# A change to a kernel

A Trainium2 kernel in raw Bass. Each change is traced through the code before it is run; then its result is given, and at the end why.

## The inputs

From the reference program:

~~~python
kernel_name = 'mk_flamingo_gated_d2_seqx_r4_1937d4'
~~~

The reference program's inputs, by name, type and shape:

~~~text
x: float32 [16, 256, 256]
ctx_1024: float32 [16, 77, 256]
mask_1x1xSxS2_fk0: float32 [1, 1, 256, 77]
mask_BxS2_bf0: bool [16, 77]
g_xattn: float32 [2]
g_ffn: float32 [2]
L0_xattn_Wq: float32 [256, 256]
L0_xattn_bq: float32 [256]
L0_xattn_Wk: float32 [256, 256]
L0_xattn_bk: float32 [256]
L0_xattn_Wv: float32 [256, 256]
L0_xattn_bv: float32 [256]
L0_xattn_Wp: float32 [256, 256]
L0_xattn_bp: float32 [256]
L0_ffn_gate_w: float32 [8, 256]
L0_ffn_w1: float32 [8, 256, 256]
L0_ffn_b1: float32 [8, 256]
L0_ffn_w2: float32 [8, 256, 256]
L0_ffn_b2: float32 [8, 256]
L0_ffn_w3: float32 [8, 256, 256]
L0_ffn_b3: float32 [8, 256]
L0_ffn_sw1: float32 [256, 256]
L0_ffn_sb1: float32 [256]
L0_ffn_sw2: float32 [256, 256]
L0_ffn_sb2: float32 [256]
L0_ffn_sw3: float32 [256, 256]
L0_ffn_sb3: float32 [256]
L1_xattn_Wq: float32 [256, 256]
L1_xattn_bq: float32 [256]
L1_xattn_Wk: float32 [256, 256]
L1_xattn_bk: float32 [256]
L1_xattn_Wv: float32 [256, 256]
L1_xattn_bv: float32 [256]
L1_xattn_Wo: float32 [256, 256]
L1_xattn_bo: float32 [256]
L1_xattn_ln1_g: float32 [256]
L1_xattn_ln1_b: float32 [256]
L1_xattn_W1: float32 [256, 1024]
L1_xattn_b1: float32 [1024]
L1_xattn_W2: float32 [1024, 256]
L1_xattn_b2: float32 [256]
L1_xattn_ln2_g: float32 [256]
L1_xattn_ln2_b: float32 [256]
L1_ffn_ln1_g: float32 [256]
L1_ffn_ln1_b: float32 [256]
L1_ffn_w1: float32 [1024, 256]
L1_ffn_b1: float32 [1024]
L1_ffn_ln2_g: float32 [1024]
L1_ffn_ln2_b: float32 [1024]
L1_ffn_w2: float32 [256, 1024]
L1_ffn_b2: float32 [256]
~~~

## The kernel

This version passes the check below. Parts that the changes do not touch are left out, as marked.

~~~python
import numpy as np
from contextlib import ExitStack
import concourse.bass as bass
from concourse import mybir
from concourse.alu_op_type import AluOpType as ALU
F32 = mybir.dt.float32
F32R = mybir.dt.float32r
U8 = mybir.dt.uint8
U32 = mybir.dt.uint32
I32 = mybir.dt.int32
ACT = mybir.ActivationFunctionType
AX = mybir.AxisListType
P = 128
BATCH, SEQ, DIM = 16, 256, 256
# ... lines 15 to 29 left out
HID = 1024
HC = HID // P
EPS = 1e-5
MASKED = -1e30
MATRIX = KC * DIM
# ... lines 35 to 40 left out
SORTED = 2 * TILES + EXPERTS
GROUP = 6
GROUPS = SORTED // GROUP
ZERO_TILES = SORTED // BATCH
FFN_COLS = 2 * KC * HID
FFN_CHUNK = FFN_COLS // BATCH
TER_COLS = KC * HID
# ... lines 48 to 75 left out
class Block:
    def __init__(self, n, parity, half, base=0):
        self.n, self.z, self.half, self.base = n, parity, half, base
        self.count = n + base
    def next(self):
        return Block(self.n + 1, 1 - self.z, self.half + self.z, self.base)
    def last(self):
        return Block(self.n - 1, 1 - self.z, self.half - (1 - self.z), self.base)
def paired_blocks(engine, count, body, base=0, reach=1):
    body(Block(0, 0, 0, base), False, reach)
    with engine.Fori(0, (count - 1 - reach) // 2) as i:
        body(Block(2 * i + 1, 1, i, base), True, reach)
        body(Block(2 * i + 2, 0, i + 1, base), True, reach)
    for n in range(count - reach, count):
        body(Block(n, n % 2, n // 2, base), True, count - 1 - n)
def lay_out(i):
# ... lines 92 to 106 left out
    arrays = {
# ... lines 108 to 112 left out
        "wa1": np.stack([flat(i[f"L1_xattn_W{n}"]) for n in "qkvo"], 1),
# ... lines 114 to 131 left out
def flamingo_kernel(nc, d, out):
# ... lines 133 to 137 left out
    with root:
        def sb(scope, name, shape, dt=F32):
            return scope.enter_context(nc.sbuf_tensor("s_" + name, shape, dt))
# ... lines 141 to 164 left out
        class AttentionSignals:
# ... lines 166 to 168 left out
            w_in = [sem(f"a_w_in{i}") for i in range(4)]
# ... lines 170 to 176 left out
            v_ones = sem("a_v_ones")
# ... lines 178 to 188 left out
            x_split = sem("a_x_split")
# ... lines 190 to 209 left out
            y_ps = sem("a_y_ps")
# ... lines 211 to 214 left out
        class Attention(AttentionSignals):
            def __init__(self, stage, scope, sums=None, w_raw=None):
                self.stage = stage
                self.base = BATCH * stage
                n = f"a{stage}_"
                two = range(2)
                self.w_raw = w_raw if stage else sb(scope, n + "w_raw", [P, 4, MATRIX])
# ... lines 222 to 227 left out
                self.bq, self.bk = COL_BQ[stage], COL_BK[stage]
# ... lines 229 to 255 left out
                if stage == 0:
                    self.mask_raw = sb(scope, n + "mask_raw", [P, BT, CTXP])
                    self.mask = sb(scope, n + "mask", [P, BT, CTXP], F32R)
                    self.ident = sb(scope, n + "ident", [P, P], F32R)
                else:
# ... lines 261 to 264 left out
                    self.mask_raw = late_sums[:, 0:BATCH * CTXP].rearrange("p (b n) -> p b n", n=CTXP)
# ... lines 266 to 273 left out
        def attention_on_vector(dve, a, z_kept, next_stats=None, next_norm=None):
            def mix(b, s):
# ... lines 276 to 287 left out
            def ln_stats(b):
                if a.stage == 0:
# ... lines 290 to 299 left out
            def ln_apply(b):
                dve.wait_ge(a.ln_rstd, b.count + 1)
                after(dve, a.xt_ps, b.count)
                if a.stage == 1:
# ... lines 304 to 308 left out
            def x_residue(b):
                dve.wait_ge(a.x_round, b.count + 1)
                dve.tensor_tensor(a.x_lo[:].rearrange("p k n -> p (k n)"), a.misc,
                                  a.x_hi[:].bitcast(F32).rearrange("p k n -> p (k n)"),
                                  ALU.subtract).then_inc(a.x_split, 1)
# ... lines 314 to 359 left out
            def residual(b):
                dve.wait_ge(a.y_ps, b.count + 1)
                y = a.misc.rearrange("p (t c) -> p t c", t=BT)
                if a.stage == 0:
# ... lines 364 to 371 left out
            dve.wait_ge(a.small_in, 32 * (a.stage + 1))
            first = Block(0, 0, 0, a.base)
            second = first.next()
            if a.stage == 1:
                for s in range(2):
                    mix(first, s)
# ... lines 378 to 383 left out
            if a.stage == 1:
                for s in range(2):
                    mix(second, s)
            ln_stats(second)
            ln_aggregate(second)
            def body(b, behind, ahead):
                mixing = ahead > 1 and a.stage == 1
# ... lines 391 to 406 left out
                if mixing:
                    mix(b.next().next(), 0)
                if behind:
                    o_residue(b.last())
                if mixing:
                    mix(b.next().next(), 1)
# ... lines 413 to 423 left out
            paired_blocks(dve, BATCH, body, a.base, 3)
# ... lines 425 to 433 left out
        def attention_on_scalar(act, a):
# ... lines 435 to 475 left out
            paired_blocks(act, BATCH, body, a.base)
# ... lines 477 to 486 left out
        def attention_on_tensor(pe, a):
# ... lines 488 to 506 left out
            def queries(b):
                pe.wait_ge(a.x_split, b.count + 1)
# ... lines 509 to 513 left out
            def score(b, j):
# ... lines 515 to 521 left out
                for c in range(2):
# ... lines 523 to 526 left out
                    if a.stage == 0:
# ... lines 528 to 562 left out
            def project(b, ahead):
                pe.wait_ge(a.o_split, b.count + 1)
                if ahead:
                    pe.wait_ge(a.q_split, b.count + 3)
                else:
                    pe.wait_ge(a.y_done, b.count + 1)
                for t in range(BT):
                    ps = a.misc[:, t * DIM:(t + 1) * DIM]
                    product(pe, ps, [(a.o_hi[:, k, t * P:(t + 1) * P], a.o_lo[:, k, t * P:(t + 1) * P],
                                      a.w_hi[:, WP, k, :], a.w_lo[:, WP, k, :]) for k in range(KC)], stop=False)
                    pe.matmul(ps, ones_r[0:1, :], a.bias_hi[:], start=False, stop=False)
                    last = pe.matmul(ps, ones_r[0:1, :], a.bias_lo[:], start=False, stop=True)
                last.then_inc(a.y_ps, 1)
# ... lines 576 to 582 stand in the diff
            transpose_x(first)
            queries(first)
            def body(b, behind, ahead):
                score(b, 0)
                if behind:
                    weigh_values(b.last(), 2)
                    transpose_prob(b.last(), 3)
                score(b, 1)
                if ahead:
                    keys_values(b.next())
                if behind:
                    weigh_values(b.last(), 3)
# ... lines 595 to 609 left out
            paired_blocks(pe, BATCH, body, a.base)
# ... lines 611 to 616 left out
        def attention_on_gpsimd(pool, a, z_kept, side_job):
# ... lines 618 to 644 left out
                        last = pool.tensor_tensor(kd[b.z][:, m], part[:, m, :].unsqueeze(1).broadcast_to([P, HPC, CTXP]),
                                                  hm, ALU.mult)
                last.then_inc(a.kd_done, 1)
            def slots_of(b):
                after(pool, a.mixed, 2 * b.n)
                pool.tensor_copy(a.slot[b.z][:], slots[:, bass.ds(BT * b.n, BT), :]).then_inc(a.slot_copied, 1)
                pool.wait_ge(a.slot_copied, b.n + 1)
            def fetch(b):
                for t in range(BT):
                    for s in range(2):
                        pool.indirect_dma_start(a.rows[:, t, s, :], None, d["sorted_y"],
                                                bass.IndirectOffsetOnAxis(ap=a.slot[b.z][:, t, s:s + 1], axis=0)).then_inc(a.rows_in[b.z], 16)
# ... lines 657 to 662 stand in the diff
                pool.memset(a.pairs[z][:], 0.0)
                pool.memset(a.v_diagonal[z][:], 0.0).then_inc(a.v_ones, 1)
            split_context(first)
            if a.stage == 1:
                slots_of(first.next())
            inverse_std(first)
            if a.stage == 1:
                fetch(first.next())
                keep_query(first)
            diagonal_keys(first)
            split_context(first.next())
            def body(b, behind, ahead):
                if ahead > 1 and a.stage == 1:
# ... lines 676 to 678 left out
                if ahead > 1 and a.stage == 1:
                    fetch(b.next().next())
                if ahead:
                    diagonal_keys(b.next())
                    if a.stage == 1:
# ... lines 684 to 687 left out
            paired_blocks(pool, BATCH, body, a.base, 3)
        class TokenSignals:
# ... lines 690 to 695 left out
            x_split = sem("t_x_split")
        class Mixture(TokenSignals):
            def __init__(self, scope):
# ... lines 699 to 750 left out
                self.tile_out = [sem(f"m_tile_out{z}") for z in two]
# ... lines 752 to 770 left out
                self.up_done = sem("m_up_done")
# ... lines 772 to 776 left out
                self.y_ps = sem("m_y_ps")
# ... lines 778 to 782 left out
        SHARED = BATCH
        AHEAD = 2
        final_group = Block(GROUPS - 1, 1, (GROUPS - 2) // 2)
# ... lines 786 to 793 left out
        def mixture_on_sync(sp, m):
            sp.wait_ge(a0.y_done, BATCH + 1)
            sp.wait_ge(side_split, EARLY_CHUNKS)
            for dst, name in ((m.gate[:].rearrange("p k e -> p (k e)"), "gate_w"), (m.bias[:], "moe_b"),
                              (m.number[:], "tile_numbers"), (m.row_of[:], "row_of")):
                sp.dma_start(dst, d[name]).then_inc(m.small_in, 16)
            def load_late(b, behind, ahead):
                after(sp, m.late_split, b.n - 1)
                sp.dma_start(m.raw[b.z][:], d["moe_w"][:, bass.ds((EARLY_CHUNKS + b.n) * MOE_CHUNK, MOE_CHUNK)]
# ... lines 803 to 805 left out
            with sp.Fori(1, LATE_CHUNKS // 2) as i:
                load_late(Block(2 * i, 0, i), True, True)
                load_late(Block(2 * i + 1, 1, i), True, True)
            load_late(Block(LATE_CHUNKS - 1, 0, LATE_CHUNKS // 2), True, False)
            sp.wait_ge(m.scattered, 16 * 2 * TILES)
            sorted_x, sorted_y = (d[n].rearrange("(t p) c -> p t c", p=P) for n in ("sorted_x", "sorted_y"))
            def load(g):
                after(sp, m.t_ps, SHARED + GROUP * (g.n - 1))
                sp.dma_start(m.tile_x[g.z], sorted_x[:, bass.ds(GROUP * g.n, GROUP), :]).then_inc(m.tile_in[g.z], 16)
            def store(g):
                sp.wait_ge(m.y_done, SHARED + GROUP * (g.n + 1))
# ... lines 817 to 822 stand in the diff
                if behind:
                    store(g.last())
            paired_blocks(sp, GROUPS, body)
            store(Block(GROUPS - 1, 1, (GROUPS - 2) // 2))
        def mixture_on_gpsimd(pool, m):
            pool.wait_ge(a0.y_done, BATCH + 1)
            for e in range(EXPERTS):
                last = pool.memset(m.rank[:, e:e + 1], float(EXPERTS - e))
            last.then_inc(m.const_done, 1)
            pool.memset(m.restart[:], 1.0).then_inc(m.const_done, 1)
            pool.memset(m.earlier[:], 1.0).then_inc(m.const_done, 1)
# ... lines 834 to 854 left out
            paired_blocks(pool, MB, body)
# ... lines 856 to 863 left out
            pool.wait_ge(m.up_done, SHARED)
            pool.wait_ge(m.slots_done, 2)
            def choose(g, behind, ahead):
                for j in range(GROUP):
                    n = GROUP * g.n + j
                    after(pool, m.y_ps, SHARED + n - CHOICES + 1)
                    column = m.chosen[:, bass.ds(n, 1)].broadcast_to([BIAS_ROWS, P])
                    pool.tensor_tensor(m.choice_of(g, j), column, ones[0:BIAS_ROWS, :], ALU.mult).then_inc(m.chosen_done, 1)
            paired_blocks(pool, GROUPS, choose)
        def mixture_on_scalar(act, m):
            act.wait_ge(a0.y_done, BATCH + 1)
            act.wait_ge(m.small_in, 64)
            act.activation(m.bias_parts[:], m.bias[:], ACT.Copy).then_inc(m.small_round, 1)
            def norm_copied(b, behind, ahead):
                act.wait_ge(m.xt_ps, b.n + 1)
                after(act, m.logits_ps, b.n - 1)
                act.activation(m.h[b.z][:], m.norm_bank[b.z], ACT.Copy).then_inc(m.x_round, 1)
            paired_blocks(act, BATCH, norm_copied)
            act.wait_ge(m.logits_read, 1)
            act.activation(m.p, m.p, ACT.Exp).then_inc(m.gate_exp, 1)
            def shared_rounded(b):
                act.wait_ge(m.t_ps, b.n + 1)
# ... lines 886 to 898 stand in the diff
            paired_blocks(act, BATCH, shared)
            def x_rounded(g, j):
                act.wait_ge(m.t_ps, SHARED + GROUP * g.n + j + 1)
                act.activation(m.x_hi[j % 2][:, :, 0:P], m.xt_bank[:, :, 0:P], ACT.Copy).then_inc(m.t_round, 1)
            def activate(g, j):
                act.wait_ge(m.up_done, SHARED + GROUP * g.n + j + 1)
                act.activation(m.h[j % 2][:, 0], m.tile_up_ps[:, j % 2, 0:DIM], ACT.Silu).then_inc(m.silu_done, 1)
            def h_rounded(g, j):
                act.wait_ge(m.ht_ps, GROUP * g.n + j + 1)
                act.activation(m.h_hi[j % 2][:, :, 0:P], m.ht_bank, ACT.Copy).then_inc(m.h_round, 1)
            def output(g, j):
                act.wait_ge(m.y_ps, SHARED + GROUP * g.n + j + 1)
# ... lines 911 to 917 stand in the diff
            def tiles_of(g, behind, ahead):
                for j in range(GROUP):
                    activate(g, j)
                    at(g, j - 1, behind, ahead, h_rounded)
                    at(g, j + AHEAD, behind, ahead, x_rounded)
                    at(g, j - 2, behind, ahead, output)
            paired_blocks(act, GROUPS, tiles_of)
            h_rounded(final_group, GROUP - 1)
            output(final_group, GROUP - 2)
            output(final_group, GROUP - 1)
        def mixture_on_vector(dve, m):
# ... lines 929 to 955 left out
            paired_blocks(dve, MB, norm)
            def shared_residue(b):
                dve.wait_ge(m.t_round, b.n + 1)
                dve.tensor_tensor(m.x_lo[b.z][:], m.xt_bank, m.x_hi[b.z][:].bitcast(F32),
                                  ALU.subtract).then_inc(m.x_split, 1)
# ... lines 961 to 987 left out
            shared_residue(first)
# ... lines 989 to 1005 left out
            step(dve.tensor_tensor_scan(m.ends[:], ones[:, 0:EXPERTS], m.tiles_of[:], 0.0, ALU.mult, ALU.add))
            step(dve.tensor_tensor(m.starts[:], m.ends[:], m.tiles_of[:], ALU.subtract))
            step(dve.tensor_scalar(m.starts[:], m.starts[:], float(P), None, ALU.mult))
            step(dve.tensor_tensor(m.place, m.count, m.total_ps, ALU.subtract))
            step(dve.tensor_tensor(m.place, m.place, m.rank_ps, ALU.add))
            step(dve.tensor_tensor(m.place, m.place, m.starts[:].unsqueeze(2).broadcast_to([P, EXPERTS, TILES]), ALU.add))
            place = m.place.rearrange("p e t -> p t e")
            for s in range(2):
                step(dve.tensor_tensor(m.rest, place, m.pick[s].bitcast(F32), ALU.mult))
                step(dve.tensor_reduce(m.top[:, :, 0], m.rest, AX.X, ALU.add))
                last = dve.tensor_copy(slots[:, :, s:s + 1], m.top[:])
# ... lines 1017 to 1027 stand in the diff
                                  ALU.add).then_inc(m.slots_done, 1)
            def add(b):
                dve.wait_ge(m.y_ps, b.n + 1)
# ... lines 1031 to 1051 stand in the diff
                                  ALU.subtract).then_inc(m.t_split, 1)
            def h_residue(g, j):
                dve.wait_ge(m.h_round, SHARED + GROUP * g.n + j + 1)
                dve.tensor_tensor(m.h_lo[j % 2][:, :, 0:P], m.ht_bank, m.h_hi[j % 2][:, :, 0:P].bitcast(F32),
                                  ALU.subtract).then_inc(m.h_split, 1)
            def gate(g, j):
                dve.wait_ge(m.silu_done, SHARED + GROUP * g.n + j + 1)
                h = m.h[j % 2][:, 0]
# ... lines 1060 to 1065 stand in the diff
                    at(g, j - 1, behind, ahead, h_residue)
                    at(g, j + AHEAD, behind, ahead, x_residue)
            paired_blocks(dve, GROUPS, tiles_of)
            h_residue(final_group, GROUP - 1)
        def mixture_on_tensor(pe, m):
            def every_block(body):
                for n in range(BATCH):
                    body(Block(n, n % 2, n // 2), n > 0, n < BATCH - 1)
            def transpose_normed(b, bank):
                tokens = m.xn[:, BT * b.n:BT * (b.n + 1), :]
                for k in range(KC):
                    for t in range(BT):
# ... lines 1078 to 1096 left out
            def shared_transposed(b):
                transpose_normed(b, m.xt_bank).then_inc(m.t_ps, 1)
# ... lines 1099 to 1102 left out
                pe.matmul(m.total_ps, ones_r[:], both, start=True, stop=True).then_inc(m.ranks_ps, 1)
            shared_transposed(Block(0, 0, 0))
            up_w = [m.chunk(k) for k in range(KC)]
            down_w = [w.rearrange("p (k c) -> p k c", k=KC) for w in m.chunk(KC)]
            def shared_down(b):
                pe.wait_ge(m.h_split, b.n + 1)
                after(pe, m.y_done, b.n)
                for t in range(BT):
                    part = slice(t * P, (t + 1) * P)
                    product(pe, m.y_ps_bank[:, t], [(m.h_hi[b.z][:, k, part], m.h_lo[b.z][:, k, part], down_w[0][:, k], down_w[1][:, k])
                                                    for k in range(KC)], stop=False)
                    last = pe.matmul(m.y_ps_bank[:, t], m.shared_choice[:], m.bias_parts[:, 2 * DIM:], start=False, stop=True)
# ... lines 1115 to 1120 stand in the diff
                        part = slice(g * DIM + o * P, g * DIM + (o + 1) * P)
# ... lines 1122 to 1136 stand in the diff
                after(pe, m.t_split, GROUP * g.n + j)
                for k in range(KC):
                    last = pe.transpose(m.xt_bank[:, k, 0:P], m.tile_x[g.z][:, j, k * P:(k + 1) * P], ident[:])
                last.then_inc(m.t_ps, 1)
            def weights(g, j):
                return pe.value_load(m.expert[0:1, bass.ds(GROUP * g.n + j, 1)], min_val=EXPERT_COLS,
                                     max_val=EXPERTS * EXPERT_COLS)
            def part(at, n):
                return m.w[:, bass.ds(at + n * MOE_CHUNK, MOE_CHUNK)]
            def up(g, j, w):
                n = GROUP * g.n + j
                pe.wait_ge(m.chosen_done, n + 1)
# ... lines 1149 to 1151 left out
                product(pe, ps, [(m.x_hi[j % 2][:, k, 0:P], m.x_lo[j % 2][:, k, 0:P], part(w, 2 * k), part(w, 2 * k + 1))
                                 for k in range(KC)], start=False).then_inc(m.up_done, 1)
            def transpose_h(g, j):
                n = GROUP * g.n + j
                pe.wait_ge(m.gated, SHARED + n + 1)
                pe.wait_ge(m.h_split, SHARED + n)
                for k in range(KC):
                    last = pe.transpose(m.ht_bank[:, k], m.h[j % 2][:, 0, k * P:(k + 1) * P], ident[:])
                last.then_inc(m.ht_ps, 1)
            def down(g, j, w):
                n = GROUP * g.n + j
                hi, lo = (part(w, 2 * KC + n).rearrange("p (k c) -> p k c", k=KC) for n in range(2))
                pe.wait_ge(m.h_split, SHARED + n + 1)
                pe.wait_ge(m.y_done, SHARED + n)
# ... lines 1166 to 1175 stand in the diff
                    offset[j] = weights(g, j)
                    up(g, j, offset[j])
                    at(g, j - 1, behind, ahead, transpose_h)
                    at(g, j + AHEAD, behind, ahead, transpose_x)
                    at(g, j - 2, behind, ahead, lambda group, tile: down(group, tile, offset[j - 2]))
            paired_blocks(pe, GROUPS, tiles_of)
            transpose_h(final_group, GROUP - 1)
            for j in (GROUP - 2, GROUP - 1):
                down(final_group, j, weights(final_group, j))
        class ParameterSignals(TokenSignals):
            small_in = sem("p_small_in")
            bias_round = sem("p_bias_round")
            bias_split = sem("p_bias_split")
        class FeedForward(ParameterSignals):
            def __init__(self, scope, w_raw):
# ... lines 1191 to 1195 left out
                self.x1 = [w_raw[:, KC * z:KC * (z + 1)].rearrange("p i (k c) -> p (i k) c", k=KC) for z in range(2)]
# ... lines 1197 to 1201 left out
                self.y_sum = sem("f_y_sum")
# ... lines 1203 to 1209 left out
                self.x_done = sem("f_x_done")
                self.x1_scaled = sem("f_x1_scaled")
                self.up_done = sem("f_up_done")
# ... lines 1213 to 1215 left out
                self.y_ps = sem("f_y_ps")
# ... lines 1217 to 1234 left out
        def ffn_on_scalar(act, f):
# ... lines 1236 to 1239 left out
            act.wait_ge(a1.y_done, 2 * BATCH + 1)
# ... lines 1241 to 1252 left out
            def body(b, behind, ahead):
                for m in range(HC):
                    at = HC * b.n + m
                    act.wait_ge(f.up_done, at + 1)
# ... lines 1257 to 1269 left out
            paired_blocks(act, MB, body, f.base)
        def ffn_on_gpsimd(pool, f):
# ... lines 1272 to 1290 left out
            paired_blocks(pool, MB, body, f.base)
# ... lines 1292 to 1323 left out
        def ffn_on_vector(dve, f):
            def x_residue(b):
                dve.wait_ge(f.x_round, b.count + 1)
                dve.tensor_tensor(f.x_lo[b.z][:], f.xt_bank, f.x_hi[b.z][:].bitcast(F32),
                                  ALU.subtract).then_inc(f.x_split, 1)
            def sums(b):
                dve.wait_ge(f.y_ps, b.n + 1)
                if isinstance(b.n, int):
                    after(dve, f.x_done, b.n)
                else:
                    dve.wait_ge(f.x_split, b.count + 2)
# ... lines 1335 to 1392 left out
            paired_blocks(dve, MB, body, f.base)
# ... lines 1394 to 1398 left out
        def ffn_on_tensor(pe, f):
            w1 = [both[:, 0:KC * HID].rearrange("p (k n) -> p k n", k=KC) for both in (ffn_hi, ffn_lo)]
            w2 = [both[:, KC * HID:].rearrange("p (k n) -> p k n", k=HC) for both in (ffn_hi, ffn_lo)]
            def transpose_x(b):
                pe.wait_ge(f.ln_done, b.count + 1)
                after(pe, f.x_split, b.count)
# ... lines 1405 to 1408 left out
            def up(b, m):
                part = slice(m * P, (m + 1) * P)
                pe.wait_ge(f.x_split, b.count + 1)
                after(pe, f.gelu_done, HC * b.n + m - 3)
                product(pe, f.up_ps[:, m % 4], [(w1[0][:, k, part], w1[1][:, k, part], f.x_hi[b.z][:, k], f.x_lo[b.z][:, k])
                                                for k in range(KC)]).then_inc(f.up_done, 1)
            def down(b, m):
# ... lines 1416 to 1428 left out
                if m == HC - 1:
                    last.then_inc(f.y_ps, 1)
            pe.wait_ge(side_split, 2 * BATCH)
            pe.wait_ge(a1.y_done, 2 * BATCH + 1)
# ... lines 1433 to 1451 left out
            paired_blocks(pe, MB, body, f.base)
        class Ternary(ParameterSignals):
            def __init__(self, scope):
                self.raw = sb(scope, "t_raw", [P, 2, TER_COLS])
                self.code = sb(scope, "t_code", [P, 2, TER_COLS], F32R)
                self.b1 = sb(scope, "t_b1", [2, HID])
                self.b1_parts = sb(scope, "t_b1_parts", [2, HID], F32R)
                self.b2 = sb(scope, "t_b2", [P, DIM])
                self.g2 = sb(scope, "t_g2", [P, HID])
# ... lines 1461 to 1485 left out
                self.up_done = sem("r_up_done")
                self.gelu_done = sem("r_gelu_done")
                self.gh_done = sem("r_gh_done")
                self.bn2_done = sem("r_bn2_done")
                self.agg2_done = sem("r_agg2_done")
                self.norm_step = sem("r_norm_step")
                self.rg_done = sem("r_rg_done")
                self.ht_ps = sem("r_ht_ps")
                self.h_round = sem("r_h_round")
                self.h_split = sem("r_h_split")
                self.y_ps = sem("r_y_ps")
                self.centred = sem("r_centred")
                self.x_shift = sem("r_x_shift")
                self.x_done = sem("r_x_done")
            def work_buffers(self, work):
                two, four = range(2), range(4)
                self.rows_hi = sb(work, "t_rows_hi", [P, 2, HC, P], F32R)
                self.rows_lo = sb(work, "t_rows_lo", [P, 2, HC, P], F32R)
                self.xn = sb(work, "t_xn", [P, MT, DIM])
                self.xa = sb(work, "t_xa", [P, KC, MN])
                self.x_hi = [sb(work, "t_x_hi0", [P, KC, MN], F32R)]
                self.x_lo = [sb(work, "t_x_lo0", [P, KC, MN], F32R)]
                self.x_hi.append(sb(work, "t_x_hi1", [P, KC, MN], F32R))
                self.x_lo.append(sb(work, "t_x_lo1", [P, KC, MN], F32R))
                self.mean_row = sb(work, "t_mean_row", [P, DIM])
                self.shift_row = sb(work, "t_shift_row", [P, DIM])
                self.y = sb(work, "t_y", [P, DIM])
                self.h = [sb(work, f"t_h{z}", [P, HID]) for z in two]
                self.gh = [sb(work, f"t_gh{z}", [P, HID]) for z in two]
                self.stats2 = [sb(work, f"t_stats2{z}", [P, 2, 6]) for z in four]
                self.mv2 = [sb(work, f"t_mv2{z}", [P, 2]) for z in four]
                self.var2 = [sb(work, f"t_var2{z}", [P, 1]) for z in four]
                self.rstd2 = [sb(work, f"t_rstd2{z}", [P, 1]) for z in four]
                self.rg = [sb(work, f"t_rg{z}", [P, 1]) for z in four]
                self.h_hi = [sb(work, f"t_h_hi{z}", [P, HC, P], F32R) for z in two]
                self.h_lo = [sb(work, f"t_h_lo{z}", [P, HC, P], F32R) for z in two]
                self.up_ps = PSUM[:, 0:4, :].rearrange("p (z b) n -> p z b n", z=2)
                self.ht_bank = PSUM[:, 4:6, :]
                self.y_bank = PSUM[:, 6, 0:DIM]
                self.xt_bank = PSUM[:, 7, :]
                self.rows_ps_bank = PSUM[:, 6:8, 0:DIM]
                self.total = PSUM[:, 7, 0:2]
        def ternary_weights_on_tensor(pe, w):
            pe.wait_ge(w.sums_done, 1)
            pe.matmul(w.total, ones[:], w.sums[:], start=True, stop=True).then_inc(w.total_ps, 1)
        def ternary_weights_on_vector(dve, w):
# ... lines 1532 to 1541 left out
            dve.tensor_scalar(w.size[:], w.total, 1.0 / (HID * DIM), 1e-5, ALU.mult, ALU.max).then_inc(w.size_done, 1)
# ... lines 1543 to 1572 left out
        def x_affine(act, w, b, k):
            act.wait_ge(w.xk_ps, KC * b.n + k + 1)
            if k == 0:
                after(act, w.x_split, b.count)
# ... lines 1577 to 1581 left out
        def ternary_on_scalar(act, w):
            act.wait_ge(f.y_ps, MB)
            def gelu(b, t):
                at = MT * b.n + t
                act.wait_ge(w.up_done, at + 1)
# ... lines 1587 to 1590 left out
            def rounded(b, t):
                at = MT * b.n + t
                act.wait_ge(w.ht_ps, at + 1)
                after(act, w.y_ps, at - 1)
# ... lines 1595 to 1608 left out
            paired_blocks(act, MB, body, w.base)
# ... lines 1610 to 1613 left out
        def ternary_on_gpsimd(pool, w):
            def scale_h(b, t):
# ... lines 1616 to 1618 left out
                pool.tensor_tensor(w.gh[t % 2][:], w.h[t % 2][:], w.g2[:], ALU.mult).then_inc(w.gh_done, 1)
# ... lines 1620 to 1646 left out
            paired_blocks(pool, MB, body, w.base)
# ... lines 1648 to 1667 left out
        def ternary_residue(dve, w, b):
            dve.wait_ge(w.x_round, b.count + 1)
            dve.tensor_tensor(w.x_lo[b.z][:], w.xa[:], w.x_hi[b.z][:].bitcast(F32), ALU.subtract).then_inc(w.x_split, 1)
        def ternary_on_vector(dve, w):
# ... lines 1672 to 1685 left out
            def residual(b, t):
                at = MT * b.n + t
                dve.wait_ge(w.y_ps, at + 1)
# ... lines 1689 to 1724 left out
            paired_blocks(dve, MB, body, w.base)
# ... lines 1726 to 1736 left out
        def ternary_on_tensor(pe, w):
            w1 = w.code[:, 0].rearrange("p (k n) -> p k n", k=KC)
            w2 = w.code[:, 1].rearrange("p (k n) -> p k n", k=HC)
            def up(b, t):
                part = slice(t * P, (t + 1) * P)
                pe.wait_ge(w.x_split, b.count + 1)
# ... lines 1743 to 1750 left out
                last.then_inc(w.up_done, 1)
            def transpose_h(b, t):
# ... lines 1753 to 1757 left out
                for k in range(HC):
                    last = pe.transpose(w.ht_bank[:, k // 4, k % 4 * P:(k % 4 + 1) * P], w.gh[t % 2][:, k * P:(k + 1) * P], ident[:])
                last.then_inc(w.ht_ps, 1)
            def down(b, t):
# ... lines 1762 to 1767 left out
                last.then_inc(w.y_ps, 1)
# ... lines 1769 to 1797 left out
            paired_blocks(pe, MB, body, w.base)
# ... lines 1799 to 1801 left out
            down(final, MT - 1)
        weight_scope = root.enter_context(ExitStack())
        moe_w = sb(weight_scope, "moe_w", [P, (EXPERTS + 1) * EXPERT_COLS], F32R)
        weight_scope.close()
        early_scope = root.enter_context(ExitStack())
        sb(early_scope, "moe_early_place", [P, EARLY_CHUNKS * 2 * MOE_CHUNK], F32R)
        zeros = sb(early_scope, "zeros", [P, DIM])
        moe_raw = [sb(early_scope, f"moe_raw{z}", [P, MOE_CHUNK]) for z in range(2)]
        a0 = Attention(0, early_scope)
        early_scope.close()
        mix_scope = root.enter_context(ExitStack())
# ... lines 1813 to 1822 stand in the diff
        a1 = Attention(1, att1_scope, z_sum, a1_w_raw)
        att1_scope.close()
        f.later_buffers(layer1_scope)
        w = Ternary(layer1_scope)
        layer1_scope.close()
        w.work_buffers(root)
        side_in = [sem(f"side_in{z}") for z in range(2)]
        side_round = sem("side_round")
        side_split = sem("side_split")
        zeros_out = sem("zeros_out")
        out_done = sem("out_done")
        WA_ORDER = (1, 2, 0, 3)
        block = root.enter_context(nc.Block())
        @block.sync
        def _(sp):
            def load(a, b):
                if a.stage == 0:
                    after(sp, a.x_in[b.z], 16 * b.half)
                    sp.dma_start(tiles(b), x_dram[:, bass.ds(BT * b.n, BT), :]).then_inc(a.x_in[b.z], 16)
                after(sp, a.ctx_split, b.count - 1)
                sp.dma_start(a.ctx[b.z][:], ctx_dram[bass.ds(b.n, 1)].rearrange("o p k n -> p (o k) n")).then_inc(a.ctx_in[b.z], 16)
            def spread(a, b):
                sp.wait_ge(a.x_split, b.count + 1)
                values = a.v[b.z][:].rearrange("k (m h) n -> k m h n", m=KC)
                for h, key, keys, c, row in value_pieces():
                    at = column_of(c) + (h - heads_of(c)[0]) * VW
                    sp.dma_start(a.v_diagonal[b.z][row:row + keys, :, at:at + VW],
                                 values[key:key + keys, :, h]).then_inc(a.v_spread[b.z], 16)
            def load_moe(b):
                after(sp, side_split, b.count - 1)
                sp.dma_start(moe_raw[b.z][:], d["moe_w"][:, bass.ds(b.n * MOE_CHUNK, MOE_CHUNK)]).then_inc(side_in[b.z], 16)
            for n in range(2):
                load(a0, Block(n, n, 0))
            sp.wait_ge(pool_const, 6)
            def clear(b, count=ZERO_TILES):
                sp.dma_start(d["sorted_x"].rearrange("(t p) c -> p t c", p=P)[:, bass.ds(ZERO_TILES * b.n, count), :],
                             zeros[:].unsqueeze(1).broadcast_to([P, count, DIM])).then_inc(zeros_out, 16)
            load_moe(Block(0, 0, 0))
            sp.wait_ge(a0.v_ones, 2)
# ... lines 1862 to 1865 left out
                if ahead:
                    load_moe(b.next())
                    spread(a0, b.next())
                clear(b)
            paired_blocks(sp, BATCH, body, 0, 3)
            clear(Block(BATCH, 0, BATCH // 2), SORTED - ZERO_TILES * BATCH)
            mixture_on_sync(sp, mix)
            sp.wait_ge(mix.y_done, SHARED + SORTED)
            def load_ffn(b):
                after(sp, side_split, b.count - 1)
                sp.dma_start(ffn_raw[b.z][:], d["ffn_w"][:, bass.ds(b.n * FFN_CHUNK, FFN_CHUNK)]).then_inc(side_in[b.z], 16)
# ... lines 1877 to 1883 stand in the diff
                    load(a1, b.next().next())
                if ahead:
                    load_ffn(b.next())
                    spread(a1, b.next())
            paired_blocks(sp, BATCH, body, a1.base, 3)
            sp.wait_ge(a1.y_done, 2 * BATCH + 1)
            sp.wait_ge(side_split, 2 * BATCH)
            for n, name in enumerate(("ter_w1", "ter_w2")):
                sp.dma_start(w.raw[:, n], d[name]).then_inc(w.raw_in, 16)
            for b in range(BATCH):
                sp.wait_ge(w.x_done, BT * (b + 1))
                sp.dma_start(out_dram[:, BT * b:BT * (b + 1), :], x[:, BT * b:BT * (b + 1), :]).then_inc(out_done, 16)
            sp.wait_ge(out_done, 16 * BATCH)
        @block.gpsimd
        def _(pool):
# ... lines 1899 to 1903 left out
            pool.memset(a0.mask_raw[:], 0.0).then_inc(pool_const, 1)
# ... lines 1905 to 1916 left out
                pool.wait_ge(side_in[b.z], 16 * (b.half + 1))
                pool.tensor_tensor(hi, moe_raw[b.z][:], one([P, MOE_CHUNK]), ALU.mult).then_inc(side_round, 1)
                pool.wait_ge(side_round, b.n + 1)
                pool.tensor_tensor(lo, moe_raw[b.z][:], hi.bitcast(F32), ALU.subtract).then_inc(side_split, 1)
            attention_on_gpsimd(pool, a0, None, split_moe)
            mixture_on_gpsimd(pool, mix)
            def split_ffn(b):
                part = bass.ds(b.n * FFN_CHUNK, FFN_CHUNK)
                pool.wait_ge(side_in[b.z], 16 * (b.half + b.base // 2 + 1))
                pool.tensor_tensor(ffn_hi[:, part], ffn_raw[b.z][:], one([P, FFN_CHUNK]), ALU.mult).then_inc(side_round, 1)
                pool.wait_ge(side_round, b.count + 1)
# ... lines 1928 to 1936 stand in the diff
        @block.scalar
        def _(act):
            act.dma_start(a0.w_raw[:, 1], d["wa0"][:, 1]).then_inc(a0.w_in[1], 16)
            act.dma_start(a0.w_raw[:, 2], d["wa0"][:, 2]).then_inc(a0.w_in[2], 16)
            act.dma_start(cols[:], d["cols"]).then_inc(consts_in, 16)
            act.dma_start(a0.bv[:], d["bv"][0].partition_broadcast(CTXP)).then_inc(a0.small_in, 16)
            act.dma_start(a0.w_raw[:, 0], d["wa0"][:, 0]).then_inc(a0.w_in[0], 16)
            act.dma_start(a0.bias_raw[:], d["bias"][0:1]).then_inc(a0.small_in, 16)
            act.dma_start(gates_raw[:], d["gates"].partition_broadcast(P)).then_inc(consts_in, 16)
            act.wait_ge(pool_const, 5)
            act.dma_start(a0.mask_raw[:, :, 0:CTX], d["mask_q"].rearrange("(t p) n -> p t n", p=P)).then_inc(a0.mask_in, 16)
            act.dma_start(a0.w_raw[:, 3], d["wa0"][:, 3]).then_inc(a0.w_in[3], 16)
            for n, i in enumerate(WA_ORDER):
                act.wait_ge(a0.w_in[i], 16)
                act.activation(a0.w_hi[:, i].rearrange("p k n -> p (k n)"), a0.w_raw[:, i], ACT.Copy).then_inc(a0.w_round, 1)
                if n == 0:
                    act.wait_ge(consts_in, 32)
                    act.wait_ge(a0.small_in, 32)
                    act.activation(a0.bias_hi[:], a0.bias_raw[:], ACT.Copy).then_inc(a0.bias_round, 1)
                    act.activation(gates[:], gates_raw[:], ACT.Tanh).then_inc(gates_done, 1)
# ... lines 1957 to 1964 stand in the diff
            act.dma_start(f.norm1[:].rearrange("p r c -> p (r c)"),
                          d["norms"][0:2].rearrange("r c -> (r c)").partition_broadcast(P)).then_inc(f.small_in, 16)
            for n, i in enumerate(WA_ORDER):
                act.wait_ge(a1.w_in[i], 32)
                act.activation(a1.w_hi[:, i].rearrange("p k n -> p (k n)"), a1.w_raw[:, i], ACT.Copy).then_inc(a1.w_round, 1)
                if n == 0:
                    act.wait_ge(a1.small_in, 64)
                    act.activation(a1.bias_hi[:], a1.bias_raw[:], ACT.Copy).then_inc(a1.bias_round, 1)
            attention_on_scalar(act, a1)
            ffn_on_scalar(act, f)
            ternary_on_scalar(act, w)
        @block.vector
        def _(dve):
# ... lines 1978 to 1982 left out
            for n, i in enumerate(WA_ORDER):
                dve.wait_ge(a0.w_round, n + 1)
                dve.tensor_tensor(a0.w_lo[:, i].rearrange("p k n -> p (k n)"), a0.w_raw[:, i],
                                  a0.w_hi[:, i].bitcast(F32).rearrange("p k n -> p (k n)"), ALU.subtract).then_inc(a0.w_split, 1)
            dve.wait_ge(a0.mask_in, 16)
            dve.tensor_scalar(a0.mask[:], a0.mask_raw[:], 0.0, MASKED, ALU.is_equal, ALU.mult).then_inc(a0.mask_done, 1)
            attention_on_vector(dve, a0, None)
            mixture_on_vector(dve, mix)
            dve.wait_ge(mix.y_done, SHARED + SORTED)
            dve.wait_ge(a1.bias_round, 2)
            dve.tensor_tensor(a1.bias_lo[:], a1.bias_raw[:], a1.bias_hi[:].bitcast(F32), ALU.subtract).then_inc(a1.bias_split, 1)
            for n, i in enumerate(WA_ORDER):
                dve.wait_ge(a1.w_round, 4 + n + 1)
# ... lines 1996 to 2002 stand in the diff
            attention_on_vector(dve, a1, z_sum, lambda: ffn_first_stats_on_vector(dve, f), lambda: ffn_first_norm_on_vector(dve, f))
            ffn_on_vector(dve, f)
            ternary_on_vector(dve, w)
        @block.tensor
        def _(pe):
            attention_on_tensor(pe, a0)
            mixture_on_tensor(pe, mix)
            attention_on_tensor(pe, a1)
            ffn_on_tensor(pe, f)
            ternary_on_tensor(pe, w)
_SHAPE = (BATCH, SEQ, DIM)
# ... lines 2014 to 2023 left out
~~~

## The check

Each version is built for the chip and then run in the instruction-level simulator with its race detector on. The run must end, and the outputs must be finite and agree with the reference within bounds. A version can fail by a data race, a semaphore race, a deadlock, NaN or inf, wrong values, a read of memory that it has not written, or a refusal by the build. The simulator fills memory that was never written with NaN and refuses most reads of bytes that still belong to an earlier tile.

## Change 1, to the kernel above

~~~diff
--- before.py
+++ after.py
@@ -576,7 +576,7 @@
             pe.wait_ge(consts_done, 1)
             pe.wait_ge(a.bias_split, a.stage + 1)
             pe.wait_ge(a.mask_done, a.stage + 1)
-            pe.wait_ge(a.v_ones, 2 * (a.stage + 1))
+            pe.wait_ge(a.v_ones, 2 + 3 * a.stage)
             pe.wait_ge(a.w_split, 4 * (a.stage + 1))
             first = Block(0, 0, 0, a.base)
             keys_values(first)
@@ -657,6 +657,8 @@
             first = Block(0, 0, 0, a.base)
             if a.stage == 1:
                 slots_of(first)
+                for z in range(2):
+                    pool.wait_ge(mix.tile_out[z], 16 * GROUPS // 2)
                 fetch(first)
             for z in range(2):
                 pool.memset(a.v[z][:], 1.0)
@@ -817,6 +819,9 @@
                 sp.dma_start(sorted_y[:, bass.ds(GROUP * g.n, GROUP), :], m.tile_y[g.z]).then_inc(m.tile_out[g.z], 16)
             sp.wait_ge(m.t_ps, SHARED)
             load(Block(0, 0, 0))
+            sp.wait_ge(m.y_ps, SHARED)
+            for i in WA_ORDER:
+                sp.dma_start(a1.w_raw[:, i], d["wa1"][:, i]).then_inc(a1.w_in[i], 16)
             def body(g, behind, ahead):
                 if ahead:
                     load(g.next())
@@ -886,13 +891,13 @@
                 act.activation(m.x_hi[b.z][:], m.xt_bank, ACT.Copy).then_inc(m.t_round, 1)
             shared_rounded(Block(0, 0, 0))
             def shared(b, behind, ahead):
+                if ahead:
+                    shared_rounded(b.next())
                 act.wait_ge(m.up_done, b.n + 1)
                 after(act, m.h_split, b.n - 1)
                 for o in range(KC):
                     last = act.activation(m.h[b.z][:, o], m.up_ps[:, 0, o], ACT.Silu, bias=cols[:, COL_B1 + o:COL_B1 + o + 1])
                 last.then_inc(m.silu_done, 1)
-                if ahead:
-                    shared_rounded(b.next())
                 act.wait_ge(m.gated, b.n + 1)
                 after(act, m.y_ps, b.n - 1)
                 act.activation(m.h_hi[b.z][:], m.h[b.z][:], ACT.Copy).then_inc(m.h_round, 1)
@@ -911,7 +916,7 @@
                 if j == 0:
                     after(act, m.tile_out[g.z], 16 * g.half)
                 act.activation(m.tile_y[g.z][:, j, :], m.y_ps_bank[:, 0], ACT.Copy).then_inc(m.y_done, 1)
-            act.wait_ge(m.y_ps, SHARED)
+            act.wait_ge(m.up_done, SHARED)
             act.wait_ge(m.scattered, 16 * 2 * TILES)
             for j in range(AHEAD):
                 x_rounded(Block(0, 0, 0), j)
@@ -1017,11 +1022,12 @@
                 if s == 0:
                     step(last)
             last.then_inc(m.slots_done, 1)
-            def tile_experts():
+            def experts_ended():
                 step(dve.tensor_scalar(m.expert_f, m.number[:], m.ends[0:BIAS_ROWS, 0:1], None, ALU.is_ge))
                 for e in range(1, EXPERTS):
                     step(dve.scalar_tensor_tensor(m.expert_f, m.number[:], m.ends[0:BIAS_ROWS, e:e + 1], m.expert_f,
                                                   ALU.is_ge, ALU.add))
+            def tile_experts():
                 step(dve.tensor_scalar(m.expert_f, m.expert_f, EXPERTS - 1.0, None, ALU.min))
                 step(dve.tensor_scalar(m.chosen, m.expert_f, m.row_of[:, 0:1], None, ALU.is_equal))
                 dve.tensor_scalar(m.expert[:], m.expert_f[0:1, :], float(EXPERT_COLS), float(EXPERT_COLS), ALU.mult,
@@ -1031,21 +1037,22 @@
                 xb = tiles(b)
                 dve.scalar_tensor_tensor(xb, m.y_ps_bank, gates[:, 2:3], xb, ALU.mult, ALU.add).then_inc(m.y_done, 1)
             def shared(b, behind, ahead):
+                if ahead:
+                    shared_residue(b.next())
                 dve.wait_ge(m.silu_done, b.n + 1)
                 for o in range(KC):
                     last = dve.scalar_tensor_tensor(m.h[b.z][:, o], m.up_ps[:, 1, o], cols[:, COL_B3 + o:COL_B3 + o + 1],
                                                     m.h[b.z][:, o], ALU.add, ALU.mult)
                 last.then_inc(m.gated, 1)
-                if ahead:
-                    shared_residue(b.next())
                 dve.wait_ge(m.h_round, b.n + 1)
                 dve.tensor_tensor(m.h_lo[b.z][:], m.h[b.z][:], m.h_hi[b.z][:].bitcast(F32), ALU.subtract).then_inc(m.h_split, 1)
                 if behind:
                     add(b.last())
-                if not ahead:
+                if not behind:
+                    experts_ended()
+                if ahead == 1:
                     tile_experts()
-            paired_blocks(dve, BATCH, shared)
-            add(Block(BATCH - 1, 1, (BATCH - 2) // 2))
+            paired_blocks(dve, BATCH, shared, 0, 3)
             def x_residue(g, j):
                 dve.wait_ge(m.t_round, SHARED + GROUP * g.n + j + 1)
                 dve.tensor_tensor(m.x_lo[j % 2][:, :, 0:P], m.xt_bank[:, :, 0:P], m.x_hi[j % 2][:, :, 0:P].bitcast(F32),
@@ -1060,6 +1067,8 @@
                 dve.tensor_tensor(h, m.tile_up_ps[:, j % 2, DIM:], h, ALU.mult).then_inc(m.gated, 1)
             for j in range(AHEAD):
                 x_residue(first, j)
+                if j == 0:
+                    add(Block(BATCH - 1, 1, (BATCH - 2) // 2))
             def tiles_of(g, behind, ahead):
                 for j in range(GROUP):
                     gate(g, j)
@@ -1115,6 +1124,8 @@
                 last.then_inc(m.y_ps, 1)
             def shared(b, behind, ahead):
                 pe.wait_ge(m.x_split, b.n + 1)
+                if ahead:
+                    shared_transposed(b.next())
                 after(pe, m.gated, b.n)
                 for g in range(2):
                     for o in range(KC):
@@ -1122,15 +1133,12 @@
                         last = product(pe, m.up_ps[:, g, o], [(up_w[k][0][:, part], up_w[k][1][:, part],
                                                                m.x_hi[b.z][:, k], m.x_lo[b.z][:, k]) for k in range(KC)])
                 last.then_inc(m.up_done, 1)
-                if ahead:
-                    shared_transposed(b.next())
                 if behind:
                     shared_down(b.last())
                 else:
                     ranks()
                     pe.wait_ge(m.bias_split, 1)
             every_block(shared)
-            shared_down(Block(BATCH - 1, 1, (BATCH - 2) // 2))
             def transpose_x(g, j):
                 if j == 0:
                     pe.wait_ge(m.tile_in[g.z], 16 * (g.half + 1))
@@ -1166,10 +1174,13 @@
                 product(pe, m.y_ps_bank[:, 0], [(m.h_hi[j % 2][:, k, 0:P], m.h_lo[j % 2][:, k, 0:P], hi[:, k], lo[:, k])
                                                 for k in range(KC)], stop=False)
                 pe.matmul(m.y_ps_bank[:, 0], m.choice_of(g, j), m.bias_parts[:, 2 * DIM:], start=False, stop=True).then_inc(m.y_ps, 1)
+            pe.wait_ge(m.x_split, BATCH)
             pe.wait_ge(m.slots_done, 2)
             pe.wait_ge(m.late_split, LATE_CHUNKS)
             for j in range(AHEAD):
                 transpose_x(Block(0, 0, 0), j)
+                if j == 0:
+                    shared_down(Block(BATCH - 1, 1, (BATCH - 2) // 2))
             def tiles_of(g, behind, ahead):
                 offset = {j: weights(g.last(), j + GROUP) for j in (-2, -1) if behind}
                 for j in range(GROUP):
@@ -1813,10 +1824,10 @@
         mix = Mixture(mix_scope)
         mix_scope.close()
         layer1_scope = root.enter_context(ExitStack())
+        a1_w_raw = sb(layer1_scope, "a1_w_raw", [P, 4, MATRIX])
         z_sum = sb(layer1_scope, "z_sum", [P, TILES, DIM])
         ffn_hi = sb(layer1_scope, "ffn_hi", [P, FFN_COLS], F32R)
         ffn_lo = sb(layer1_scope, "ffn_lo", [P, FFN_COLS], F32R)
-        a1_w_raw = sb(layer1_scope, "a1_w_raw", [P, 4, MATRIX])
         f = FeedForward(layer1_scope, a1_w_raw)
         att1_scope = layer1_scope.enter_context(ExitStack())
         ffn_raw = [sb(att1_scope, f"ffn_raw{z}", [P, FFN_CHUNK]) for z in range(2)]
@@ -1877,7 +1888,7 @@
             for n in range(2):
                 load(a1, Block(n, n, 0, a1.base))
             load_ffn(Block(0, 0, 0, a1.base))
-            sp.wait_ge(a1.v_ones, 4)
+            sp.wait_ge(a1.v_ones, 5)
             spread(a1, Block(0, 0, 0, a1.base))
             def body(b, behind, ahead):
                 if ahead > 1:
@@ -1928,9 +1939,7 @@
                 pool.tensor_tensor(ffn_lo[:, part], ffn_raw[b.z][:], ffn_hi[:, part].bitcast(F32),
                                    ALU.subtract).then_inc(side_split, 1)
             pool.wait_ge(mix.y_done, SHARED + SORTED)
-            for z in range(2):
-                pool.wait_ge(mix.tile_out[z], 16 * GROUPS // 2)
-            pool.memset(a1.mask_raw, 1.0)
+            pool.memset(a1.mask_raw, 1.0).then_inc(a1.v_ones, 1)
             attention_on_gpsimd(pool, a1, z_sum, split_ffn)
             ffn_on_gpsimd(pool, f)
             ternary_on_gpsimd(pool, w)
@@ -1957,8 +1966,6 @@
             attention_on_scalar(act, a0)
             mixture_on_scalar(act, mix)
             act.wait_ge(mix.y_done, SHARED + SORTED)
-            for i in WA_ORDER:
-                act.dma_start(a1.w_raw[:, i], d["wa1"][:, i]).then_inc(a1.w_in[i], 16)
             act.dma_start(a1.bv[:], d["bv"][1].partition_broadcast(CTXP)).then_inc(a1.small_in, 16)
             act.dma_start(a1.bias_raw[:], d["bias"][1:2]).then_inc(a1.small_in, 16)
             act.dma_start(a1.mask_u8[:], d["mask_k"]).then_inc(a1.mask_in, 16)
@@ -1996,7 +2003,7 @@
                 dve.tensor_tensor(a1.w_lo[:, i].rearrange("p k n -> p (k n)"), a1.w_raw[:, i],
                                   a1.w_hi[:, i].bitcast(F32).rearrange("p k n -> p (k n)"), ALU.subtract).then_inc(a1.w_split, 1)
             dve.wait_ge(a1.mask_in, 32)
-            dve.wait_ge(a1.v_ones, 4)
+            dve.wait_ge(a1.v_ones, 3)
             dve.tensor_copy(a1.mask_raw[:, :, 0:CTX], a1.mask_u8[:]).then_inc(a1.mask_cast, 1)
             dve.wait_ge(a1.mask_cast, 1)
             dve.tensor_scalar(a1.mask[:], a1.mask_raw, MASKED, None, ALU.mult).then_inc(a1.mask_done, 1)
~~~

### Trace

1. The hunks in order.
 - PE `v_ones` wait: 2 in stage 0, 5 in stage 1 (was 4).
 - Pool: the `tile_out` waits move to between `slots_of(first)` and `fetch(first)`.
 - SP: four `a1.w_raw` loads after `m.y_ps >= SHARED`.
 - ACT `shared`: `shared_rounded(b.next())` goes first. The gate before the tiles becomes `m.up_done`.
 - DVE: `experts_ended` is split from `tile_experts`, the residue goes first, reach becomes 3, and `add(15)` lies between two `x_residue` calls.
 - PE: `shared_transposed(b.next())` comes before up, and `shared_down(15)` after the first `transpose_x`.
 - SBUF: `a1_w_raw` becomes the first tensor of layer 1.
 - SP waits `v_ones` 5, the mask memset increments `v_ones`, the ACT loads go, and DVE waits `v_ones` 3.

2. `v_ones` count. Stage 0: two `v_diagonal` memsets give 2. Then `pool.memset(a1.mask_raw, 1.0).then_inc(a1.v_ones, 1)` gives 3, and the two stage 1 memsets give 4 and 5. All three kinds come from Pool's own queue. PE waits 2 then 5, SP 2 then 5. DVE's 3 is the mask memset, which is what its `tensor_copy` into `mask_raw` must follow. Values 4 and 5 come only later. The counts agree.

3. Can `mask_raw` be cleared while a `tile_y` store still reads? `mask_raw` is a view of `late_sums`, apparently `z_sum`. `weight_scope` closes before the early and mix scopes open, so `moe_w` and layer 1 appear to share a base. One expert has chunks 0 to 5 of 512 columns, so EXPERT_COLS is 3072, or 12 KiB. `a1_w_raw` is 4*512*4 = 8 KiB; `z_sum` is 32*256*4 = 32 KiB, so it spans 8 to 40 KiB. That lies within the weights if there are at least three experts. Their last PE read precedes `mix.y_done` at SHARED + SORTED, which Pool waits for. The memset closes on that wait, as far as the printed layout goes.

4. Other writes that lost the `tile_out` order: `slots_of(first)` writes `a.slot[0]`, and DVE writes `a1.mask` after `v_ones` 3, where 4 used to imply the stores. Both sit in attention buffers whose places, and that of `tile_y`, are left out. ACT's `bv`, `bias_raw` and `w_hi` writes already had only `y_done`. An overlap cannot be shown or excluded here; it stays a residual risk. DRAM is safe: `fetch(first)` reads `sorted_y` after both `tile_out` waits.

5. Do the early `a1.w_raw` loads hit live weights? They cover columns 0 to 2047, chunks 0 to 3, which are the shared expert's up hi/lo parts for k = 0, 1. `down_w` is chunks 4 and 5, columns 2048 up. Routed experts start at EXPERT_COLS (`min_val=EXPERT_COLS`). The last reader of 0 to 2047 is up(15). `sp.wait_ge(m.y_ps, SHARED)` is reached by `shared_down(15)`, issued after up(15), and the Trainium skill's tensor engine page says matmuls complete in program order. So the DMA follows every read. `w_in` goes from 16 to 32 each, and ACT waits 32.

6. Does SP block? Before this wait it issues `load(Block(0, 0, 0))`. `y_ps` 16 needs PE past `transpose_x(0,0)`, which needs `tile_in[0]` 16: that load. It also needs `late_split`, whose loads SP issued earlier. No cycle.

7. The handover on PE: `transpose_x(0,0)`, `shared_down(15)`, `transpose_x(0,1)`. `shared_down(15)` waits `h_split` 16 and `y_done` 15. DVE gives both in `shared(15)`: h_lo, then `add(14)`. ACT `shared(15)` needs only `y_ps` 14. Then ACT `x_rounded(0,0)` waits `t_ps` 17, DVE `x_residue(0,0)` waits `t_round` 17, and `add(15)` waits `y_ps` 16, which PE can reach without DVE's second residue. `transpose_x(0,1)` waits `t_split` 1, available. Before PE reaches the handover it needs `slots_done` 2, now given in DVE block 14, which needs nothing from it. No deadlock.

8. DVE loop: reach 3, count 16. Block 0 has ahead 3 and behind False; the loop has 6 trips, blocks 1 to 12; the tail is 13, 14, 15 with ahead 2, 1, 0. `ahead == 1` holds only at 14, `not behind` only at 0, and 15 makes no residue. Residues: `first`, then 1 to 15. Adds 0 to 14 run in the loop, 15 outside. Totals are right.

9. Does `expert_f` survive from block 0 to block 14? It is a view whose definition is not printed. Only its writes in the two functions are shown; no printed shared statement names it. Its base buffer cannot be checked.

10. The shared pipeline with transposes first. Block 5: PE waits `x_split` 6, so both readers of `xt_bank`(5) are done (ACT before DVE through `t_round`). It transposes 6, then up(5). ACT `shared_rounded(6)` writes `x_hi[0]`, last read by up(4); `t_ps` 7 follows up(4) on PE. DVE's `x_lo[0]` follows `t_round`. At block 0 there is no earlier reader of parity 1 among the ups; at block 15 nothing is ahead.

11. Bank conflict? Now ACT or DVE may read `xt_bank` while PE writes `up_ps`. The passing order already let PE write `xt_bank` for b+1 while ACT and DVE read `up_ps` for b, unordered; one bank for both would have collided there (the PSUM page names any two engines on one bank and quadrant). So the banks differ. up(b) still waits `gated` b, which follows the silu of b-1.

12. ACT gate on `up_done` 16: `x_rounded(0,0)` writes `x_hi[0]`, last read by up(14); `x_rounded(0,1)` writes `x_hi[1]`, read by up(15). Both are closed by 16. `shared_down(15)` reads `h_hi[1]` and `h_lo[1]`, but no `x_hi`. `m.h[1]` is rewritten by `activate(0,1)` after `up_done` 18, which comes after PE's `h_split` 16.

13. `y_ps_bank`: `down(0,0)` waits `y_done` 16, that is `add(15)`. ACT's first `output` waits `y_ps` 17, after that, so the `y_done` increments of DVE and ACT stay ordered. `tile_up_ps` is written after PE has passed `h_split` 16, so the `up_ps` reads of block 15 are finished.

14. Weighing: every printed count, order and wait holds. The riskiest new access is the SP load into `a1_w_raw` over the shared up weights, closed by `sp.wait_ge(m.y_ps, SHARED)`. What remains is the unseen placing of `a.slot`, `a1.mask` and `expert_f`; a fault there would most likely be a data race. The forecast is a pass.

Verdict before the run: it passes the check (chance of passing: 73 in 100).

### Result

The version failed with a data race.

~~~text
RaceCondition: Single-core race (core 0)
WRITE(s_t_rows_hi) without proper synchronization with prior op READ(s_a1_w_raw) which is DVE instruction #1728, but this WRITE is only synchronized with DVE instructions through #1727.
Prior Instruction I-5129 : DVE TensorTensor wait:S[f_x_done]>=6 out=[dt.float32@s_f_y_set:[[1024, 128], [1, 1024]]] in=[dt.float32@PSUM_set+2048:[[4096, 128], [1, 1024]], dt.float32@s_a1_w_raw_set:[[2048, 128], [1, 1024]]] op=AluOpType.add  update:S[f_y_sum]++1
Current Instruction I-2919 : ACT Activation out=[dt.float32r@s_t_rows_hi_set:[[2048, 128], [1, 1024]]] in=[dt.float32@s_cols_set+24:[[40, 128], [1, 8], [0, 128]], 0, 1, 0] func=ActivationFunctionType.Copy 
~~~

## Trying a fix

The message sets ACT's write of the first 1024 columns of `t_rows_hi` against DVE's earlier read of the first 1024 of `a1_w_raw`, ordered only through DVE #1727. That read is likely `sums`, adding `self.x1[0]`, a view of `w_raw`. The change makes `a1_w_raw` (8 KiB) layer 1's first tensor. `layer1_scope` then closes and `work_buffers(root)` starts at the same base with `t_rows_hi`, also 8 KiB, which formerly began over `z_sum`. A repair can put late tensors in those 8 KiB. Formerly, by the printed sizes, `t_h_hi1` lay almost wholly over `x1[0]` and `t_h_lo0` mostly over `x1[1]`. Placing these two first shifts the rest, except `t_h_lo1`, by 8 KiB with `z_sum`, `ffn_hi` and `ffn_lo`. A new wait would rest on left-out lines; `t_rows_hi`'s other half over `x1[1]` is mended too.

~~~diff
--- before.py
+++ after.py
@@ -1511,4 +1511,6 @@
             def work_buffers(self, work):
                 two, four = range(2), range(4)
+                self.h_hi = [sb(work, "t_h_hi1", [P, HC, P], F32R)]
+                self.h_lo = [sb(work, "t_h_lo0", [P, HC, P], F32R)]
                 self.rows_hi = sb(work, "t_rows_hi", [P, 2, HC, P], F32R)
                 self.rows_lo = sb(work, "t_rows_lo", [P, 2, HC, P], F32R)
@@ -1529,6 +1531,6 @@
                 self.rstd2 = [sb(work, f"t_rstd2{z}", [P, 1]) for z in four]
                 self.rg = [sb(work, f"t_rg{z}", [P, 1]) for z in four]
-                self.h_hi = [sb(work, f"t_h_hi{z}", [P, HC, P], F32R) for z in two]
-                self.h_lo = [sb(work, f"t_h_lo{z}", [P, HC, P], F32R) for z in two]
+                self.h_hi.insert(0, sb(work, "t_h_hi0", [P, HC, P], F32R))
+                self.h_lo.append(sb(work, "t_h_lo1", [P, HC, P], F32R))
                 self.up_ps = PSUM[:, 0:4, :].rearrange("p (z b) n -> p z b n", z=2)
                 self.ht_bank = PSUM[:, 4:6, :]
~~~

`t_rows_hi` moves to 8 to 16 KiB, over `z_sum` again. The other early buffers through `t_x_lo0` end at 40 KiB, where `z_sum` ends, so their former overlaps return. The total stays the same, and `h_hi[0]`, `h_hi[1]` keep their list order. The remaining risk is the few hundred bytes by which `t_h_hi1` and `t_h_lo0` shift against `x1`, and a fault later in the ternary stage that this race hid. Both look small. Chance of passing: 88 in 100.

The patched version passed the check.

The pass confirms that place was the fault: both 4 KiB halves of the reused 8 KiB now go to late buffers, no wait is added and the early `a1_w_raw` loads stay. It does not show which left-out waits guard `t_h_hi1` and `t_h_lo0`. The old and new offsets use `KC`, `MT`, `MN` and `TILES`, whose values are left out, so the near match with the former overlaps is likely, not counted. The patched version was not run on a chip.

## Why change 1 failed

Closing a scope frees its place, not its contents: each first write there must follow the last read or write through any view of what stood there. `self.x1 = [w_raw[:, KC * z:...` keeps `a1_w_raw` in use through the feed-forward part. Before the change `z_sum` stood at that base, and the `a1_w_raw` place came to later work buffers. A wait for PE's signal is not by itself a wait for DVE's `f.y_sum`. The line that writes `t_rows_hi` is left out, so the wait in front of it is not shown; that its waits reach only DVE #1727 is in the message.

The overview page calls unsynchronised access by two engines a real hazard, so a chip could add overwritten `x1` (not run).

The trace in hindsight. Steps 3 and 5 handled the move of `a1_w_raw` but looked only backwards, at the weights that lay there before. No step asked who takes the place afterwards. Step 3 had already computed its size, 8 KiB at the base of layer 1, yet no step followed the tensor past the layer 1 attention weights.

Two printed places would have raised the question: `self.x1 = [w_raw[:, KC * z:...` in `FeedForward`, and `layer1_scope.close()` just before `w.work_buffers(root)`.

Step 14 therefore ranked the wrong access as riskiest and guessed that any race would lie in `a.slot`, `a1.mask` or `expert_f`. The message names none of them. The recounts of `v_ones`, of the DVE blocks and of the handover stand. The patched version leaves all of them as they were and changes only the order of the work buffers.

To carry over. When a change reorders allocations in a scope, follow each moved tensor and all its views to their last access, and compare that with the first write of every buffer later placed over the same bytes: a wait on the matmul's signal does not cover another engine's read that starts from that same signal.
